# PSUM placement of the group mean and variance matmuls in the second normalisation, with the spectral stages that follow it

A Trainium2 kernel in raw Bass, reviewed for correctness before it was run.

## The reference

~~~python
import numpy as np
import jax
import jax.numpy as jnp
def _softmax(x, axis=-1):
    return jax.nn.softmax(x, axis=axis)
def _gelu(x):
    return jax.nn.gelu(x, approximate=True)
def _silu(x):
    return jax.nn.silu(x)
def _sigmoid(x):
    return jax.nn.sigmoid(x)
def _layernorm(x, axis=-1, eps=1e-5):
    m = jnp.mean(x, axis=axis, keepdims=True)
    v = jnp.var(x, axis=axis, keepdims=True)
    return (x - m) / jnp.sqrt(v + eps)
def _scatter_add(tgt, idx, src, axis=0):
    return tgt.at[idx].add(src)
def _segment_sum(src, seg, n):
    return jax.ops.segment_sum(src, seg, n)
kernel_name = 'mk_conv_preact_d2_conv_nchw32_e1a23c'
def setup_inputs(seed: int = 0):
    np.random.seed(seed)
    _w = jnp.asarray
    def _rec_inputs():
        import jax
        import jax.numpy as jnp
        _gk = jax.random.key(seed)
        x = -7.109e-05 + 0.9999 * jax.random.normal(jax.random.fold_in(_gk, 1), (8, 32, 512, 512), jnp.float32)
        return x
    x = _rec_inputs()
    def _L0_conv_setup():
        import jax, jax.numpy as jnp
        import numpy as np
        from jax import lax
        MAXV = 127.0
        def _quantize_per_tensor(t):
            s = jnp.max(jnp.abs(t))
            q = jnp.clip(jnp.round(t * (MAXV / s)), -MAXV, MAXV)
            return (q, s)
        key = jax.random.key(seed)
        k1, k2, k3 = jax.random.split(key, 3)
        x = jax.random.normal(k1, (8, 32, 512, 512), dtype=jnp.float32)
        weight = jax.random.normal(k2, (32, 32, 3, 3), dtype=jnp.float32) * 0.06
        bias = jax.random.normal(k3, (32,), dtype=jnp.float32) * 0.05
        return {'x': x, 'weight': weight, 'bias': bias}
    _L0_conv_all = _L0_conv_setup()
    _L0_conv_in = {k: v for k, v in _L0_conv_all.items() if k in ('weight', 'bias', )}
    del _L0_conv_all
    def _L1_conv_setup():
        import jax, jax.numpy as jnp
        import numpy as np
        B, DV, NX, NY = (8, 32, 256, 256)
        KX, KY = (16, 16)
        key = jax.random.key(seed)
        k1, k2, k3 = jax.random.split(key, 3)
        x = jax.random.normal(k1, (B, DV, NX, NY), dtype=jnp.float32)
        R_real = jax.random.uniform(k2, (DV, DV, 2 * KX, KY), dtype=jnp.float32)
        R_imag = jax.random.uniform(k3, (DV, DV, 2 * KX, KY), dtype=jnp.float32)
        return {'x': x, 'R_real': R_real, 'R_imag': R_imag}
    _L1_conv_all = _L1_conv_setup()
    _L1_conv_in = {k: v for k, v in _L1_conv_all.items() if k in ('R_real', 'R_imag', )}
    del _L1_conv_all
    return {
        "x": x,
        "L0_conv_weight": _L0_conv_in["weight"],
        "L0_conv_bias": _L0_conv_in["bias"],
        "L1_conv_R_real": _L1_conv_in["R_real"],
        "L1_conv_R_imag": _L1_conv_in["R_imag"],
    }
def reference(x, L0_conv_weight, L0_conv_bias, L1_conv_R_real, L1_conv_R_imag):
    import jax
    import jax.numpy as jnp
    def _L0_conv_ref(x, weight, bias):
        import jax, jax.numpy as jnp
        import numpy as np
        from jax import lax
        MAXV = 127.0
        def _quantize_per_tensor(t):
            s = jnp.max(jnp.abs(t))
            q = jnp.clip(jnp.round(t * (MAXV / s)), -MAXV, MAXV)
            return (q, s)
        qx, sx = _quantize_per_tensor(x)
        qw, sw = _quantize_per_tensor(weight)
        out = lax.conv_general_dilated(qx, qw, window_strides=(1, 1), padding=((1, 1), (1, 1)), dimension_numbers=('NCHW', 'OIHW', 'NCHW'))
        out = out * (sx * sw / (MAXV * MAXV))
        return out + bias.reshape(1, -1, 1, 1)
    def _L1_conv_ref(x, R_real, R_imag):
        import jax, jax.numpy as jnp
        import numpy as np
        B, DV, NX, NY = (8, 32, 256, 256)
        KX, KY = (16, 16)
        nX, nY = (x.shape[-2], x.shape[-1])
        kX = R_real.shape[2] // 2
        kY = R_real.shape[3]
        xf = jnp.fft.rfft2(x, norm='ortho')
        ix = jnp.concatenate([jnp.arange(kX), nX - kX + jnp.arange(kX)])
        xc = xf[:, :, ix, :kY]
        R = jax.lax.complex(R_real, R_imag)
        y = jnp.einsum('ijab,ejab->eiab', R, xc)
        out_f = jnp.zeros_like(xf).at[:, :, ix, :kY].set(y)
        return jnp.fft.irfft2(out_f, s=(nX, nY), norm='ortho')
    def _gn(v, G=16, eps=1e-5):
        B_, C_, H_, W_ = v.shape
        g = v.reshape(B_, G, C_ // G, H_, W_)
        m = jnp.mean(g, axis=(2, 3, 4), keepdims=True)
        s = jnp.var(g, axis=(2, 3, 4), keepdims=True)
        return ((g - m) / jnp.sqrt(s + eps)).reshape(v.shape)
    def _ln_c(v, eps=1e-6):
        m = jnp.mean(v, axis=1, keepdims=True)
        s = jnp.var(v, axis=1, keepdims=True)
        return (v - m) / jnp.sqrt(s + eps)
    def _ln_t(v, eps=1e-5):
        m = jnp.mean(v, axis=-1, keepdims=True)
        s = jnp.var(v, axis=-1, keepdims=True)
        return (v - m) / jnp.sqrt(s + eps)
    def _to_tokens(v):
        B_, C_, H_, W_ = v.shape
        return v.reshape(B_, C_, H_ * W_).transpose(0, 2, 1)
    def _from_tokens(t, like):
        B_, C_, H_, W_ = like.shape
        return t.transpose(0, 2, 1).reshape(B_, C_, H_, W_)
    x = x + _L0_conv_ref(_gn(x), L0_conv_weight, L0_conv_bias)
    x = x + _L1_conv_ref(_gn(x), L1_conv_R_real, L1_conv_R_imag)
    return x
_drawn_inputs = setup_inputs
def setup_inputs(seed=0):
    import zlib
    import numpy as np
    out = dict(_drawn_inputs(seed))
    spreads = {}
    factors = {}
    for name, (base, spread) in spreads.items():
        noise = np.random.default_rng([zlib.crc32(name.encode()), seed]).standard_normal(out[name].shape)
        drawn = base * np.exp(spread * noise) if base else spread * noise
        out[name] = jnp.asarray(drawn.astype(out[name].dtype))
    for name, factor in factors.items():
        out[name] = (out[name] * factor).astype(out[name].dtype)
    return out
~~~

## The kernel before

This version failed with a data race:

~~~text
PsumBankConflict: PSUM bank conflict (core 0): PE WRITE(ps1) and the earlier DVE READ(ps1) both use PSUM bank 7, partitions 0-31, and nothing orders them: the earlier instruction is DVE instruction #2533 and engine PE is only synchronized with DVE instructions through #2530. Two engines may not access one 2048-byte PSUM bank within the same 32-partition quadrant at the same time, reads included and whether or not their bytes overlap (here partitions 0-127 on DVE and 0-127 on PE): the bank is one single-ported RAM per partition and the hardware does not arbitrate. On trn2 the NEFF runs to completion and NRT reports TRAINIUM_NC_ERROR_TYPE_PSUM_COLLISION (NRT_EXEC_COMPLETED_WITH_ERR, code 1004), a colliding read can return corrupted data and a colliding Activation or DVE write is mostly dropped; measured for every pairing of a PE write, an Activation read or write and a DVE read or write in one block, clean across quadrants and across banks. Order the two with a semaphore wait, or put them on different banks. (neuron-cc's scheduler fences such pairs, in a pass concourse does not run; Tile serializes the accesses to each PSUM bank.)
Prior Instruction I-1995 : DVE TensorTensor wait:S[dve_chain]>=26 out=[dt.float32@dev_set:[[256, 128], [1, 128]]] in=[dt.float32@dev_set+128:[[256, 128], [1, 128]], dt.float32@ps1_set+1664:[[2048, 128], [1, 128]]] op=AluOpType.add  update:S[dve_chain]++1
[cut]
~~~

~~~python
import numpy as np
import concourse.bass as bass
from concourse import mybir
from contextlib import ExitStack
F32 = mybir.dt.float32
BF16 = mybir.dt.bfloat16
ALU = mybir.AluOpType
ACT = mybir.ActivationFunctionType
AXX = mybir.AxisListType.X
ds = bass.ds
C = 32
HW = 512
GC = 2
NG = C // GC
KM = 16
NJ = 4
MAGIC = 12582912.0
QMAX = 127.0
EPS = 1e-5
WP = HW + 4
NS = KM + 1
NK = 2 * NS
def build(nc, x, wt, bias, rt, eh, ew, gj, ei, ident, mean, gsel, bsel, pair, edge, out):
    B = x.shape[0]
    NB = min(4, B)
    HB = B // NB
    NT = B * NG
    GT = B * C
    CT = NB * C
    FT = GC * HW * HW // 128
    NCH = HW // 16
    T = B * NCH
    SL = 8
    NBODY = T // SL
    BPB = NCH // SL
    SH = BPB.bit_length() - 1
    FC = NJ * HW
    x1 = nc.dram_tensor("x1_scratch", [B, C, HW, HW], F32, kind="Internal").ap()
    x_groups = x.rearrange("b (g c) (p h) w -> (b g) (c p) (h w)", c=GC, p=64)
    x_rows = x.rearrange("b c (n g r) w -> b n r c g w", g=4, r=4)
    x1_rows = x1.rearrange("b c (n g r) w -> b n r c g w", g=4, r=4)
    x1_chan = x1.rearrange("b c (p j) w -> (b c) p (j w)", j=NJ)
    out_chan = out.rearrange("b c (p j) w -> (b c) p (j w)", j=NJ)
    ctx = ExitStack()
    with ctx:
        def sb(name, shape, dt=F32):
            return ctx.enter_context(nc.sbuf_tensor(name, shape, dt))
        def sem(name):
            return ctx.enter_context(nc.semaphore(name))
        ring = sb("ring", [128, SL * FC])
        area = sb("area", [128, max(NJ * NK * CT, 7 * FT // 2)])
        x2 = sb("x2", [128, KM * KM * 2 * B])
        spec = sb("spec", [128, 2 * 2 * KM * KM])
        dtab = sb("dtab", [128, NK * 2 * KM])
        yz = sb("yz", [64, 4 * HW])
        ymix = sb("ymix", [C, 2 * 2 * 2 * B * 2 * KM])
        eh_s = sb("eh_s", [128, NJ * NK])
        ew_s = sb("ew_s", [128, 4 * 2 * KM])
        gj_s = sb("gj_s", [64, NJ * 128])
        ei_s = sb("ei_s", [2 * KM, HW])
        id_s = sb("id_s", [128, 128])
        mean_s = sb("mean_s", [128, 128])
        gsel_s = sb("gsel_s", [NT, 128])
        bsel_s = sb("bsel_s", [NT, B])
        pair_s = sb("pair_s", [128, 128])
        edge_s = sb("edge_s", [128, 2 * NBODY])
        ones_s = sb("ones_s", [1, 128])
        stat = sb("stat", [128, 4 * NT])
        bnst = sb("bnst", [128, 2 * NJ * 6])
        mv = sb("mv", [128, (GT + 1) * 2])
        mv1 = sb("mv1", [128, 4])
        wst = sb("wst", [128, 3 * 128 + 3 * 128])
        wq = sb("wq", [128, 3 * 128], BF16)
        wqb = sb("wqb", [64, 3 * 128], BF16)
        bcol = sb("bcol", [128, 1])
        dev = sb("dev", [128, 256])
        sc = sb("sc", [128, 40])
        qtab = sb("qtab", [128, 2 * B])
        rhs_t = sb("rhs_t", [NT, 2 * B])
        ps = [ctx.enter_context(nc.psum_tensor(f"ps{k}", [128, 2048], F32)) for k in range(2)]
        def bank(k, p=128):
            return ps[k // 4][0:p, (k % 4) * 512:(k % 4 + 1) * 512]
        junk_v = area[:, 0:FT // 2]
        junk_a = area[:, FT // 2:FT // 2 + FT]
        sqs = area[:, 3 * FT // 2:7 * FT // 2].rearrange("p (s f) -> p s f", s=2)
        qn = 16 * WP // 2
        q = area[:, 0:qn].bitcast(BF16).rearrange("p (g w) -> p g w", g=16)
        qb = area[0:64, qn:2 * qn].bitcast(BF16).rearrange("p (g w) -> p g w", g=16)
        u = area[:, 2 * qn:2 * qn + 2 * FC].rearrange("p (s f) -> p s f", s=2)
        yt = area[:, 0:NJ * NK * CT].rearrange("p (v k c) -> p v k c", v=4, k=NK)
        tmix = area[0:2 * KM, 0:GT * 64]
        r_s = ring[:, 4 * FC:8 * FC].rearrange("p (m i) -> p m i", i=C)
        def xslot(k):
            return ring[:, k * FC:(k + 1) * FC]
        def gslot(k):
            return ring[:, k * FT:(k + 1) * FT]
        x2v = x2[:].rearrange("p (m c) -> p m c", c=2 * B)
        def specv(ri, half, b4):
            n = KM * KM
            return spec[32 * b4:32 * b4 + 32, (2 * ri + half) * n:(2 * ri + half + 1) * n]
        def mixv(n, kk, ri):
            v = bank(n % 2, C)[:, 0:64 * B].rearrange("p (k y r b) -> p k r b y", k=2, y=KM, r=2)
            return v[:, kk, ri]
        ymix_v = ymix[:].rearrange("p (s k o b r y) -> p s k o b r y", s=2, k=2, o=2, b=B, r=2)
        def ymixv(n, kk, o, ri):
            return ymix_v[:, n % 2, kk, o, :, ri]
        def turnv(n, kk, o):
            return bank(4 + 2 * (n % 2) + kk, 2 * KM)[:, o * B * C:(o + 1) * B * C]
        def tmixv(n, kk, o):
            v = tmix.rearrange("p (t o x) -> p t o x", o=2, x=2 * KM)
            return v[:, :, o, 2 * n + kk]
        s_const = sem("constants_landed")
        s_rl = sem("r_landed")
        s_g_in = [sem(f"group_landed{k}") for k in range(4)]
        s_asum = sem("act_sum_done")
        s_dsum = sem("dve_sum_done")
        s_mean = sem("group_mean_done")
        s_nmean = sem("negmean_copied")
        s_sq = sem("squares_done")
        s_max = sem("largest_square_done")
        s_ones = sem("ones_done")
        s_dch = sem("dve_chain")
        s_f1p = sem("f1_pe")
        s_f1d = sem("f1_dve")
        s_f1a = sem("f1_act")
        s_wst0 = sem("weights_cleared")
        s_wl = sem("weights_landed")
        s_x_in = [sem(f"chunk_landed{k}") for k in range(SL)]
        s_x_out = [sem(f"chunk_stored{k}") for k in range(SL)]
        s_u = sem("scaled_done")
        s_r = sem("rounded_done")
        s_q = sem("quantised_done")
        s_xb = sem("bias_added")
        s_conv = sem("conv_done")
        s_ev = sem("x1_done")
        s_c_in = [sem(f"channel_landed{k}") for k in range(4)]
        s_bn = sem("bn_stats_done")
        s_ag = sem("bn_aggr_done")
        s_mv = sem("x1_stats_kept")
        s_h = sem("h_transform_done")
        s_he = sem("h_transform_copied")
        s_tr = sem("transposed")
        s_te = sem("transposed_copied")
        s_w2 = sem("w_transform_done")
        s_we = sem("w_transform_copied")
        s_mvt = sem("x1_stats_transposed")
        s_cm = sem("channel_means_ready")
        s_gm = sem("group_means_done")
        s_cv = sem("channel_variances_ready")
        s_gv = sem("group_variances_done")
        s_ve = sem("x1_variances_ready")
        s_rt = sem("x1_roots_ready")
        s_sp = sem("spectra_done")
        s_xv = sem("x2_from_vector")
        s_xa = sem("x2_from_scalar")
        s_mx = sem("mixed")
        s_mev = sem("mixed_copied_vector")
        s_mea = sem("mixed_copied_scalar")
        s_mt = sem("mixed_transposed")
        s_mtv = sem("mixed_transposed_copied_vector")
        s_mta = sem("mixed_transposed_copied_scalar")
        s_e_in = [sem(f"x1_landed{k}") for k in range(SL)]
        s_e_out = [sem(f"out_stored{k}") for k in range(SL)]
        s_tz = sem("z_weights_done")
        s_z = sem("z_done")
        s_ze = sem("z_copied")
        s_o = sem("inverse_done")
        s_add = sem("out_done")
        NCONST = 10
        block = ctx.enter_context(nc.Block())
        @block.sync
        def _(sp):
            for dst, src in ((eh_s[:], eh), (ew_s[:], ew), (gj_s[:], gj), (ei_s[:], ei), (id_s[:], ident), (mean_s[:], mean),
                             (gsel_s[:], gsel), (bsel_s[:], bsel), (pair_s[:], pair), (edge_s[:], edge)):
                sp.dma_start(dst, src).then_inc(s_const, 16)
            for k in range(4):
                sp.dma_start(gslot(k), x_groups[k]).then_inc(s_g_in[k], 16)
            with sp.Fori(1, NT // 4) as i:
                for k in range(4):
                    sp.wait_ge(s_sq, i * 4 + (k - 3))
                    sp.dma_start(gslot(k), x_groups[ds(i * 4 + k, 1)].rearrange("o p f -> (o p) f")).then_inc(
                        s_g_in[k], 16)
            def load(k, b, m):
                for r in range(4):
                    sp.dma_start(xslot(k)[32 * r:32 * r + 32, :].rearrange("p (g w) -> p g w", g=4),
                                 x_rows[ds(b, 1), ds(m * SL + k, 1), r].rearrange("o q c g w -> (o q c) g w")
                                 ).then_inc(s_x_in[k], 16)
            sp.wait_ge(s_sq, NT)
            for k in range(SL):
                load(k, 0, 0)
            with sp.Fori(1, NBODY) as i:
                for k in range(SL):
                    sp.wait_ge(s_x_out[k], i * 64)
                    load(k, (i >> SH).with_bounds(min_val=0, max_val=B - 1), (i & (BPB - 1)).with_bounds(min_val=0, max_val=BPB - 1))
            for k in range(SL):
                sp.wait_ge(s_x_out[k], NBODY * 64)
            for k in range(4):
                sp.dma_start(xslot(k), x1_chan[k]).then_inc(s_c_in[k], 16)
            sp.dma_start(ring[:, 4 * FC:8 * FC], rt).then_inc(s_rl, 16)
            with sp.Fori(1, GT // 4) as i:
                for k in range(4):
                    sp.wait_ge(s_bn, i * 4 + (k - 3))
                    sp.wait_ge(s_h, i * 4 + (k - 3))
                    sp.dma_start(xslot(k), x1_chan[ds(i * 4 + k, 1)].rearrange("o p f -> (o p) f")).then_inc(
                        s_c_in[k], 16)
            sp.wait_ge(s_bn, GT)
            sp.wait_ge(s_h, GT)
            for k in range(SL):
                if k == 4:
                    sp.wait_ge(s_mx, KM)
                sp.dma_start(xslot(k), x1_chan[k]).then_inc(s_e_in[k], 16)
            with sp.Fori(1, GT // SL) as i:
                for k in range(SL):
                    sp.wait_ge(s_e_out[k], i * 16)
                    sp.dma_start(xslot(k), x1_chan[ds(i * SL + k, 1)].rearrange("o p f -> (o p) f")).then_inc(
                        s_e_in[k], 16)
            for k in range(SL):
                sp.wait_ge(s_e_out[k], (GT // SL) * 16)
        @block.gpsimd
        def _(pool):
            nc.gpsimd.memset(wst[:], 0.0).then_inc(s_wst0, 1)
            pool.wait_ge(s_wst0, 1)
            wm = wst[:, 0:384].rearrange("p (v m) -> p v m", v=3)
            wb = wst[0:64, 384:768].rearrange("p (v m) -> p v m", v=3)
            for r in range(4):
                for ro in range(max(0, r - 1), min(4, r + 2)):
                    pool.dma_start(wm[32 * r:32 * r + 32, :, 32 * ro:32 * ro + 32],
                                   wt[:, r - ro + 1]).then_inc(s_wl, 16)
                pool.dma_start(bcol[32 * r:32 * r + 32, :], bias).then_inc(s_wl, 16)
            pool.dma_start(wb[0:32, :, 96:128], wt[:, 2]).then_inc(s_wl, 16)
            pool.dma_start(wb[32:64, :, 0:32], wt[:, 0]).then_inc(s_wl, 16)
        NWL = (10 + 4 + 2) * 16
        def col(k, p=128):
            return sc[0:p, k:k + 1]
        def st(n, c):
            return stat[:, ds(c + n * NT, 1)] if not isinstance(c, int) else stat[:, n * NT + c:n * NT + c + 1]
        @block.scalar
        def _(act):
            def group_sum(k, landed, n):
                act.wait_ge(s_g_in[k], landed)
                act.activation(junk_a, gslot(k), ACT.Identity, accum_out=st(0, n)).then_inc(s_asum, 1)
            def squares(k, n, free):
                act.wait_ge(s_mean, n + 1)
                act.activation(st(1, n), bank(k)[:, 0:1], ACT.Copy).then_inc(s_nmean, 1)
                act.wait_ge(s_nmean, n + 1)
                if free:
                    act.wait_ge(s_max, n - 1)
                act.activation(sqs[:, k % 2], gslot(k), ACT.Square, bias=st(1, n),
                               accum_out=st(2, n)).then_inc(s_sq, 1)
            for k in range(4):
                if k % 2 == 0:
                    group_sum(k, 16, k)
                if k:
                    squares(k - 1, k - 1, k - 1 >= 2)
            with act.Fori(1, NT // 4) as i:
                for k in range(4):
                    if k % 2 == 0:
                        group_sum(k, i * 16 + 16, i * 4 + k)
                    squares((k - 1) % 4, i * 4 + (k - 1), True)
            squares(3, NT - 1, True)
            act.wait_ge(s_f1d, 1)
            act.activation(sc[0:NT, 7:9], sc[0:NT, 5:7], ACT.Sqrt).then_inc(s_f1a, 1)
            def bias_add(k, done):
                act.wait_ge(s_u, done + 1)
                act.activation(xslot(k), xslot(k), ACT.Identity, bias=bcol[:, 0:1]).then_inc(s_xb, 1)
            def store(k, done, b, m):
                act.wait_ge(s_ev, done + 1)
                for r in range(4):
                    act.dma_start(x1_rows[ds(b, 1), ds(m * SL + k, 1), r].rearrange("o q c g w -> (o q c) g w"),
                                  xslot(k)[32 * r:32 * r + 32, :].rearrange("p (g w) -> p g w", g=4)
                                  ).then_inc(s_x_out[k], 16)
            act.wait_ge(s_wl, NWL)
            for k in range(SL):
                bias_add(k, k)
                if k >= 2:
                    store(k - 2, k - 2, 0, 0)
            with act.Fori(1, NBODY) as i:
                b, m = (i >> SH).with_bounds(min_val=0, max_val=B - 1), (i & (BPB - 1)).with_bounds(min_val=0, max_val=BPB - 1)
                h = i - 1
                bp, mp = (h >> SH).with_bounds(min_val=0, max_val=B - 1), (h & (BPB - 1)).with_bounds(min_val=0, max_val=BPB - 1)
                for k in range(SL):
                    bias_add(k, i * SL + k)
                    if k >= 2:
                        store(k - 2, i * SL + (k - 2), b, m)
                    else:
                        store(k + 6, i * SL + (k - 2), bp, mp)
            for k in (6, 7):
                store(k, T - SL + k, B - 1, BPB - 1)
            for hb in range(HB):
                n0 = hb * CT
                with act.Fori(0, CT // 4) as i:
                    for k in range(4):
                        act.wait_ge(s_h, i * 4 + (n0 + k + 1))
                        act.activation(yz[0:NK, k * HW:(k + 1) * HW], bank(k % 2, NK),
                                       ACT.Copy).then_inc(s_he, 1)
                act.wait_ge(s_ve, hb + 1)
                act.activation(col(7, CT), col(5, CT), ACT.Sqrt).then_inc(s_rt, 1)
                act.wait_ge(s_sp, hb + 1)
                for b4 in range(NB):
                    b = hb * NB + b4
                    for half in range(2):
                        p0 = 64 * half + 32
                        act.activation(x2v[p0:p0 + 32, :, b], specv(1, half, b4), ACT.Copy, scale=-1.0)
                        last = act.activation(x2v[p0:p0 + 32, :, B + b], specv(0, half, b4), ACT.Copy)
                last.then_inc(s_xa, 1)
            def mixed_copy(n):
                act.wait_ge(s_mx, n + 1)
                if n >= 2:
                    act.wait_ge(s_mt, n - 1)
                for kk in range(2):
                    act.activation(ymixv(n, kk, 1, 0), mixv(n, kk, 1), ACT.Copy)
                    last = act.activation(ymixv(n, kk, 1, 1), mixv(n, kk, 0), ACT.Copy, scale=-1.0)
                last.then_inc(s_mea, 1)
            def turned_copy(n):
                act.wait_ge(s_mt, n + 1)
                act.activation(tmixv(n, 1, 0), turnv(n, 1, 0), ACT.Copy)
                act.activation(tmixv(n, 1, 1), turnv(n, 1, 1), ACT.Copy).then_inc(s_mta, 1)
            for n in range(KM):
                mixed_copy(n)
                if n:
                    turned_copy(n - 1)
            turned_copy(KM - 1)
            def z_weights(k, t):
                act.activation(yz[0:2 * KM, 2 * HW + 64 * (k % 2):2 * HW + 64 * (k % 2) + 64],
                               tmix[:, ds(t * 64, 64)], ACT.Copy).then_inc(s_tz, 1)
            def z_copy(k, t):
                act.wait_ge(s_z, t + 1)
                act.activation(yz[0:64, (k % 2) * HW:(k % 2 + 1) * HW], bank(4 + k % 2, 64),
                               ACT.Copy).then_inc(s_ze, 1)
            def e_store(k, t):
                act.wait_ge(s_add, t * 2 + 2)
                act.dma_start(out_chan[ds(t, 1)].rearrange("o p f -> (o p) f"), xslot(k)).then_inc(s_e_out[k], 16)
            act.wait_ge(s_mta, KM)
            act.wait_ge(s_mtv, KM)
            z_weights(0, 0)
            z_weights(1, 1)
            for k in range(SL):
                z_copy(k, k)
                if k >= 2:
                    e_store(k - 2, k - 2)
                z_weights(k, k + 2)
            with act.Fori(1, GT // SL - 1) as i:
                for k in range(SL):
                    z_copy(k, i * SL + k)
                    e_store((k - 2) % SL, i * SL + (k - 2))
                    z_weights(k, i * SL + (k + 2))
            for k in range(SL):
                t = GT - SL + k
                z_copy(k, t)
                e_store((k - 2) % SL, t - 2)
                if t + 2 < GT:
                    z_weights(k, t + 2)
            e_store(6, GT - 2)
            e_store(7, GT - 1)
        @block.vector
        def _(dve):
            chain = [0]
            def link(ins):
                chain[0] += 1
                ins.then_inc(s_dch, 1)
                dve.wait_ge(s_dch, chain[0])
            link(nc.vector.memset(ones_s[:], 1.0))
            def group_sum(k, landed, n):
                dve.wait_ge(s_g_in[k], landed)
                nc.vector.scalar_tensor_tensor(out=junk_v, in0=gslot(k)[:, 0:FT // 2], scalar=0.0,
                                               in1=gslot(k)[:, FT // 2:FT], op0=ALU.add, op1=ALU.add,
                                               accum_out=st(0, n)).then_inc(s_dsum, 1)
            def largest(k, n):
                dve.wait_ge(s_sq, n + 1)
                nc.vector.tensor_reduce(st(3, n), sqs[:, k % 2], AXX, ALU.max).then_inc(s_max, 1)
            for k in range(4):
                if k % 2:
                    group_sum(k, 16, k)
                if k:
                    largest(k - 1, k - 1)
            with dve.Fori(1, NT // 4) as i:
                for k in range(4):
                    if k % 2:
                        group_sum(k, i * 16 + 16, i * 4 + k)
                    largest((k - 1) % 4, i * 4 + (k - 1))
            largest(3, NT - 1)
            def newton(n, w):
                v, r, t, y = (sc[0:n, c:c + w] for c in (5, 7, 9, 11))
                link(nc.vector.reciprocal(t, r))
                link(nc.vector.tensor_tensor(y, v, t, ALU.mult))
                link(nc.vector.tensor_tensor(y, y, r, ALU.add))
                link(nc.vector.tensor_scalar(y, y, 0.5, None, ALU.mult))
                link(nc.vector.reciprocal(col(13, n), col(11, n)))
            dve.wait_ge(s_f1p, 1)
            nm, sq, mxs = (bank(0, NT)[:, 128 * n:128 * n + 128] for n in range(3))
            link(nc.vector.tensor_copy(col(1, NT), nm[:, 0:1]))
            link(nc.vector.tensor_reduce(col(2, NT), sq, AXX, ALU.add))
            link(nc.vector.tensor_scalar(col(5, NT), col(2, NT), 1.0 / (128 * FT), EPS, ALU.mult, ALU.add))
            link(nc.vector.tensor_reduce(col(3, NT), mxs, AXX, ALU.max))
            nc.vector.tensor_scalar(col(6, NT), col(3, NT), 1.0e-34, None, ALU.max).then_inc(s_f1d, 1)
            dve.wait_ge(s_f1a, 1)
            newton(NT, 2)
            nc.vector.tensor_tensor(col(15, NT), col(12, NT), col(13, NT), ALU.mult).then_inc(s_f1d, 1)
            dve.wait_ge(s_wl, NWL)
            nc.vector.tensor_reduce(col(16), wst[:], AXX, ALU.max, apply_absolute_value=True).then_inc(s_f1d, 1)
            dve.wait_ge(s_f1p, 2)
            link(nc.vector.tensor_reduce(col(17, 1), bank(1, 1)[:, 0:NT], AXX, ALU.max))
            link(nc.vector.tensor_reduce(col(18, 1), bank(1, 1)[:, 128:256], AXX, ALU.max))
            link(nc.vector.reciprocal(sc[0:1, 20:22], sc[0:1, 17:19]))
            link(nc.vector.tensor_scalar(sc[0:1, 20:22], sc[0:1, 20:22], QMAX, None, ALU.mult))
            link(nc.vector.tensor_tensor(col(22, 1), col(17, 1), col(18, 1), ALU.mult))
            nc.vector.tensor_scalar(col(22, 1), col(22, 1), 1.0 / (QMAX * QMAX), None, ALU.mult).then_inc(s_f1d, 1)
            dve.wait_ge(s_f1p, 3)
            link(nc.vector.tensor_copy(sc[:, 24:27], bank(2)[:, 0:3]))
            link(nc.vector.tensor_tensor(col(27, NT), col(13, NT), col(24, NT), ALU.mult))
            nc.vector.tensor_scalar(rhs_t[:, 0:B], bsel_s[:], col(1, NT), None, ALU.mult)
            nc.vector.tensor_scalar(rhs_t[:, B:2 * B], bsel_s[:], col(27, NT), None, ALU.mult).then_inc(s_f1d, 1)
            link(nc.vector.tensor_scalar(wst[:], wst[:], col(25), None, ALU.mult))
            nc.vector.tensor_scalar(wq[:], wst[:, 0:384], MAGIC, MAGIC, ALU.add, ALU.subtract)
            link(nc.vector.tensor_scalar(wqb[:], wst[0:64, 384:768], MAGIC, MAGIC, ALU.add, ALU.subtract))
            dve.wait_ge(s_f1p, 4)
            link(nc.vector.tensor_copy(qtab[:], bank(3)[:, 0:2 * B]))
            dve.wait_ge(s_sq, NT)
            link(nc.vector.memset(q[:], 0.0))
            link(nc.vector.memset(qb[:], 0.0))
            def quantise(k, done, first_in, b, i):
                if first_in is not None:
                    dve.wait_ge(s_x_in[k], first_in)
                us = u[:, k % 2]
                mcol = qtab[:, ds(b, 1)]
                acol = qtab[:, ds(b + B, 1)]
                nc.vector.tensor_scalar(us, xslot(k), mcol, acol, ALU.add, ALU.mult).then_inc(s_u, 1)
                dve.wait_ge(s_u, done + 1)
                g0 = 4 * (k % 4)
                nc.vector.tensor_scalar(q[:, g0:g0 + 4, 2:2 + HW], us.rearrange("p (g w) -> p g w", g=4), MAGIC, MAGIC,
                                        ALU.add, ALU.subtract).then_inc(s_r, 1)
                dve.wait_ge(s_r, done + 1)
                if k == 0:
                    nc.vector.tensor_scalar(qb[0:32, 15, :], q[0:32, 0, :], edge_s[0:32, ds(i, 1)], None, ALU.mult)
                elif k == 4:
                    nc.vector.tensor_copy(qb[0:32, 15, :], q[0:32, 0, :])
                if k % 4 == 0:
                    nc.vector.tensor_copy(qb[0:32, 0:3, :], q[0:32, 1:4, :])
                else:
                    nc.vector.tensor_copy(qb[0:32, g0 - 1:g0 + 3, :], q[0:32, g0:g0 + 4, :])
                if k == 7:
                    nc.vector.tensor_scalar(qb[32:64, 0, :], q[96:128, 15, :], edge_s[96:128, ds(i + NBODY, 1)], None,
                                            ALU.mult)
                elif k == 3:
                    nc.vector.tensor_copy(qb[32:64, 0, :], q[96:128, 15, :])
                if k % 4 == 3:
                    nc.vector.tensor_copy(qb[32:64, 13:16, :], q[96:128, 12:15, :]).then_inc(s_q, 1)
                else:
                    nc.vector.tensor_copy(qb[32:64, g0 + 1:g0 + 5, :], q[96:128, g0:g0 + 4, :]).then_inc(s_q, 1)
            def combine(k, done):
                dve.wait_ge(s_conv, done + 1)
                dve.wait_ge(s_xb, done + 1)
                nc.vector.scalar_tensor_tensor(out=xslot(k), in0=ps[k % 2][:], scalar=col(26), in1=xslot(k),
                                               op0=ALU.mult, op1=ALU.add).then_inc(s_ev, 1)
            for k in range(SL):
                quantise(k, k, 64, 0, 0)
                if k >= 2:
                    combine(k - 2, k - 2)
            with dve.Fori(1, NBODY) as i:
                b = (i >> SH).with_bounds(min_val=0, max_val=B - 1)
                for k in range(SL):
                    quantise(k, i * SL + k, i * 64 + 64, b, i)
                    combine((k - 2) % SL, i * SL + (k - 2))
            nc.vector.memset(qb[0:32, 15, :], 0.0).then_inc(s_q, 1)
            combine(6, T - 2)
            combine(7, T - 1)
            def statistics(k, landed, n):
                dve.wait_ge(s_c_in[k], landed)
                o = (k % 2) * NJ * 6
                for j in range(NJ):
                    ins = nc.vector.bn_stats(bnst[:, o + 6 * j:o + 6 * j + 6], xslot(k)[:, j * HW:(j + 1) * HW])
                ins.then_inc(s_bn, 1)
                dve.wait_ge(s_bn, n + 1)
                if not isinstance(n, int) or n >= 1:
                    dve.wait_ge(s_ag, n)
                o2 = 2 * ((k + 1) % 2)
                nc.vector.tensor_copy(mv[:, ds(n * 2, 2)], mv1[:, o2:o2 + 2])
                nc.vector.bn_aggr(mv1[:, 2 * (k % 2):2 * (k % 2) + 2], bnst[:, o:o + NJ * 6]).then_inc(s_ag, 1)
            def keep_turned(k, n, c):
                dve.wait_ge(s_tr, n + 1)
                nc.vector.tensor_copy(yt[:, :, :, ds(c, 1)],
                                      bank(2 + k % 2)[:, 0:4 * NK].rearrange("p (v k o) -> p v k o", v=4, o=1)
                                      ).then_inc(s_te, 1)
            link(nc.vector.memset(mv1[:], 0.0))
            for hb in range(HB):
                n0 = hb * CT
                for k in range(4):
                    statistics(k, n0 * 4 + 16, n0 + k)
                    if k >= 2:
                        keep_turned(k, n0 + k - 2, k - 2)
                with dve.Fori(1, CT // 4) as i:
                    for k in range(4):
                        statistics(k, i * 16 + (n0 * 4 + 16), i * 4 + (n0 + k))
                        keep_turned(k, i * 4 + (n0 + k - 2), i * 4 + (k - 2))
                keep_turned(0, n0 + CT - 2, CT - 2)
                keep_turned(1, n0 + CT - 1, CT - 1)
                dve.wait_ge(s_ag, n0 + CT)
                nc.vector.tensor_copy(mv[:, 2 * (n0 + CT):2 * (n0 + CT) + 2], mv1[:, 2:4]).then_inc(s_mv, 1)
                dve.wait_ge(s_mvt, hb + 1)
                mt, vt = bank(7, CT)[:, 0:128], bank(7, CT)[:, 128:256]
                link(nc.vector.tensor_reduce(col(0, CT), mt, AXX, ALU.add))
                nc.vector.tensor_scalar(col(1, CT), col(0, CT), 1.0 / 128, None, ALU.mult).then_inc(s_cm, 1)
                dve.wait_ge(s_cm, hb + 1)
                link(nc.vector.tensor_scalar(dev[0:CT, 0:128], mt, col(1, CT), None, ALU.subtract))
                link(nc.vector.tensor_tensor(dev[0:CT, 128:256], dev[0:CT, 0:128], dev[0:CT, 0:128], ALU.mult))
                link(nc.vector.tensor_tensor(dev[0:CT, 0:128], dev[0:CT, 128:256], vt, ALU.add))
                link(nc.vector.tensor_reduce(col(2, CT), dev[0:CT, 0:128], AXX, ALU.add))
                link(nc.vector.tensor_scalar(col(3, CT), col(2, CT), 1.0 / 128, None, ALU.mult))
                dve.wait_ge(s_gm, hb + 1)
                link(nc.vector.tensor_tensor(col(31, CT), col(1, CT), bank(7, CT)[:, 256:257], ALU.subtract))
                link(nc.vector.tensor_tensor(col(32, CT), col(31, CT), col(31, CT), ALU.mult))
                nc.vector.tensor_tensor(col(33, CT), col(32, CT), col(3, CT), ALU.add).then_inc(s_cv, 1)
                dve.wait_ge(s_gv, hb + 1)
                nc.vector.tensor_scalar(col(5, CT), bank(7, CT)[:, 320:321], EPS, None, ALU.add).then_inc(s_ve, 1)
                dve.wait_ge(s_rt, hb + 1)
                newton(CT, 1)
                dve.wait_ge(s_w2, hb + 1)
                for k0, k1 in ((0, 16), (16, 32), (32, NK)):
                    last = nc.vector.tensor_scalar(dtab[0:CT, k0 * 32:k1 * 32], bank(4 + k0 // 16, CT)[:, 0:(k1 - k0) * 32],
                                                   col(13, CT), None, ALU.mult)
                last.then_inc(s_we, 1)
                dve.wait_ge(s_we, hb + 1)
                if hb:
                    dve.wait_ge(s_xa, hb)
                v = dtab[0:CT, :].rearrange("p (k o y) -> p k o y", o=2, y=KM)
                sv = spec[0:CT, :].rearrange("p (r h k y) -> p r h k y", r=2, h=2, k=KM)
                nc.vector.tensor_tensor(sv[:, 0, 0], v[:, 0:KM, 0], v[:, NS:NS + KM, 1], ALU.subtract)
                nc.vector.scalar_tensor_tensor(out=sv[:, 1, 0], in0=v[:, NS:NS + KM, 0], scalar=-1.0,
                                               in1=v[:, 0:KM, 1], op0=ALU.mult, op1=ALU.subtract)
                nc.vector.tensor_tensor(sv[:, 0, 1], v[:, 1:NS, 0], v[:, NS + 1:NK, 1], ALU.add)
                link(nc.vector.tensor_tensor(sv[:, 1, 1], v[:, NS + 1:NK, 0], v[:, 1:NS, 1], ALU.subtract))
                nc.vector.tensor_scalar(spec[0:CT, 0:1], col(31, CT), float(HW), col(13, CT), ALU.mult,
                                        ALU.mult).then_inc(s_sp, 1)
                dve.wait_ge(s_sp, hb + 1)
                for b4 in range(NB):
                    b = hb * NB + b4
                    for half in range(2):
                        p0 = 64 * half
                        nc.vector.tensor_copy(x2v[p0:p0 + 32, :, b], specv(0, half, b4))
                        last = nc.vector.tensor_copy(x2v[p0:p0 + 32, :, B + b], specv(1, half, b4))
                last.then_inc(s_xv, 1)
            def mixed_copy(n):
                dve.wait_ge(s_mx, n + 1)
                if n >= 2:
                    dve.wait_ge(s_mt, n - 1)
                for kk in range(2):
                    nc.vector.tensor_copy(ymixv(n, kk, 0, 0), mixv(n, kk, 0))
                    last = nc.vector.tensor_copy(ymixv(n, kk, 0, 1), mixv(n, kk, 1))
                last.then_inc(s_mev, 1)
            def turned_copy(n):
                dve.wait_ge(s_mt, n + 1)
                nc.vector.tensor_copy(tmixv(n, 0, 0), turnv(n, 0, 0))
                nc.vector.tensor_copy(tmixv(n, 0, 1), turnv(n, 0, 1)).then_inc(s_mtv, 1)
            for n in range(KM):
                mixed_copy(n)
                if n:
                    turned_copy(n - 1)
            turned_copy(KM - 1)
            with dve.Fori(0, GT // SL) as i:
                for k in range(SL):
                    dve.wait_ge(s_e_in[k], i * 16 + 16)
                    for hj in range(2):
                        dve.wait_ge(s_o, i * (2 * SL) + (2 * k + hj + 1))
                        half = xslot(k)[:, hj * 2 * HW:(hj + 1) * 2 * HW]
                        nc.vector.tensor_tensor(half, ps[0][:, hj * 2 * HW:(hj + 1) * 2 * HW], half,
                                                ALU.add).then_inc(s_add, 1)
        @block.tensor
        def _(pe):
            mm = nc.tensor.matmul
            pe.wait_ge(s_const, 16 * NCONST)
            with pe.Fori(0, NT // 4) as i:
                for k in range(4):
                    pe.wait_ge(s_dsum if k % 2 else s_asum, i * 2 + (k // 2 + 1))
                    mm(bank(k)[:, 0:1], mean_s[:], st(0, i * 4 + k), start=True, stop=True).then_inc(s_mean, 1)
            pe.wait_ge(s_sq, NT)
            pe.wait_ge(s_max, NT)
            for n in range(3):
                last = nc.tensor.transpose(bank(0, NT)[:, 128 * n:128 * n + 128],
                                           stat[:, (n + 1) * NT:(n + 2) * NT], id_s[:])
            last.then_inc(s_f1p, 1)
            pe.wait_ge(s_f1d, 3)
            nc.tensor.transpose(bank(1, 1)[:, 0:NT], col(15, NT), id_s[0:NT, 0:NT])
            nc.tensor.transpose(bank(1, 1)[:, 128:256], col(16), id_s[:]).then_inc(s_f1p, 1)
            pe.wait_ge(s_f1d, 4)
            mm(bank(2)[:, 0:3], ones_s[:], sc[0:1, 20:23], start=True, stop=True).then_inc(s_f1p, 1)
            pe.wait_ge(s_f1d, 5)
            mm(bank(3)[:, 0:2 * B], gsel_s[:], rhs_t[:], start=True, stop=True).then_inc(s_f1p, 1)
            def conv(k, t, free):
                pe.wait_ge(s_q, t + 2)
                if free:
                    pe.wait_ge(s_ev, t - 1)
                g0 = 4 * (k % 4)
                for dw in range(3):
                    for g in range(4):
                        mm(bank(4 * (k % 2) + g), wq[:, dw * 128:(dw + 1) * 128], q[:, g0 + g, 1 + dw:1 + dw + HW],
                           start=(dw == 0), stop=False)
                for dw in range(3):
                    for g in range(4):
                        last = mm(bank(4 * (k % 2) + g), wqb[:, dw * 128:(dw + 1) * 128],
                                  qb[:, g0 + g, 1 + dw:1 + dw + HW], start=False, stop=(dw == 2))
                last.then_inc(s_conv, 1)
            for k in range(SL):
                conv(k, k, k >= 2)
            with pe.Fori(1, NBODY) as i:
                for k in range(SL):
                    conv(k, i * SL + k, True)
            def along_h(k, landed, n):
                pe.wait_ge(s_c_in[k], landed)
                if not isinstance(n, int) or n >= 2:
                    pe.wait_ge(s_he, n - 1)
                if not isinstance(n, int) or n >= 4:
                    pe.wait_ge(s_te, n - 3)
                for j in range(NJ):
                    last = mm(bank(k % 2, NK), eh_s[:, j * NK:(j + 1) * NK], xslot(k)[:, j * HW:(j + 1) * HW],
                              start=(j == 0), stop=(j == NJ - 1))
                last.then_inc(s_h, 1)
            def turn(k):
                for v in range(4):
                    last = nc.tensor.transpose(bank(2 + k % 2)[:, v * NK:(v + 1) * NK],
                                               yz[0:NK, k * HW + v * 128:k * HW + (v + 1) * 128],
                                               id_s[0:NK, 0:NK])
                last.then_inc(s_tr, 1)
            pe.wait_ge(s_ev, T)
            for hb in range(HB):
                n0 = hb * CT
                for k in range(4):
                    along_h(k, n0 * 4 + 16, n0 + k)
                    if k >= 2:
                        turn(k - 2)
                with pe.Fori(1, CT // 4) as i:
                    for k in range(4):
                        along_h(k, i * 16 + (n0 * 4 + 16), i * 4 + (n0 + k))
                        turn((k - 2) % 4)
                for k in (2, 3):
                    n = n0 + CT - 4 + k
                    pe.wait_ge(s_he, n + 1)
                    pe.wait_ge(s_te, n - 1)
                    turn(k)
                pe.wait_ge(s_mv, hb + 1)
                mvv = mv[:].rearrange("p (t s) -> p t s", s=2)
                for s_ in range(2):
                    last = nc.tensor.transpose(bank(7, CT)[:, 128 * s_:128 * s_ + 128], mvv[:, n0 + 1:n0 + CT + 1, s_], id_s[:])
                last.then_inc(s_mvt, 1)
                pe.wait_ge(s_te, n0 + CT)
                if hb:
                    pe.wait_ge(s_we, hb)
                for kx in range(NK):
                    for v in range(4):
                        last = mm(bank(4 + kx // 16, CT)[:, (kx % 16) * 32:(kx % 16) * 32 + 32], yt[:, v, kx, :],
                                  ew_s[:, v * 32:(v + 1) * 32], start=(v == 0), stop=(v == 3))
                last.then_inc(s_w2, 1)
                pe.wait_ge(s_cm, hb + 1)
                mm(bank(7, CT)[:, 256:257], pair_s[0:CT, 0:CT], col(1, CT), start=True, stop=True).then_inc(s_gm, 1)
                pe.wait_ge(s_cv, hb + 1)
                mm(bank(7, CT)[:, 320:321], pair_s[0:CT, 0:CT], col(33, CT), start=True, stop=True).then_inc(s_gv, 1)
            def mix(n):
                if n >= 2:
                    pe.wait_ge(s_mev, n - 1)
                    pe.wait_ge(s_mea, n - 1)
                half, k = divmod(2 * n, KM)
                for m in range(2 * KM):
                    md = k * KM + m
                    last = mm(bank(n % 2, C)[:, m * 2 * B:(m + 1) * 2 * B], r_s[64 * half:64 * half + 64, md, :],
                              x2v[64 * half:64 * half + 64, md, :], start=True, stop=True)
                last.then_inc(s_mx, 1)
            def turn_mixed(n):
                pe.wait_ge(s_mev, n + 1)
                pe.wait_ge(s_mea, n + 1)
                if n >= 2:
                    pe.wait_ge(s_mtv, n - 1)
                    pe.wait_ge(s_mta, n - 1)
                for kk in range(2):
                    for o in range(2):
                        for b in range(B):
                            last = nc.tensor.transpose(turnv(n, kk, o)[:, b * C:(b + 1) * C],
                                                       ymix_v[:, n % 2, kk, o, b].rearrange("p r y -> p (r y)"),
                                                       id_s[0:C, 0:C])
                last.then_inc(s_mt, 1)
            pe.wait_ge(s_rl, 16)
            pe.wait_ge(s_xv, HB)
            pe.wait_ge(s_xa, HB)
            for n in range(KM):
                mix(n)
                if n:
                    turn_mixed(n - 1)
            turn_mixed(KM - 1)
            def along_w(k, t, n):
                pe.wait_ge(s_tz, n + 1)
                if not isinstance(n, int) or n >= 2:
                    pe.wait_ge(s_ze, n - 1)
                mm(bank(4 + k % 2, 64), yz[0:2 * KM, 2 * HW + 64 * (k % 2):2 * HW + 64 * (k % 2) + 64], ei_s[:],
                   start=True, stop=True).then_inc(s_z, 1)
            def inverse(k, n):
                pe.wait_ge(s_ze, n + 1)
                for hj in range(2):
                    if not isinstance(n, int) or n >= 1:
                        pe.wait_ge(s_add, n * 2 + (hj - 1))
                    for j in (2 * hj, 2 * hj + 1):
                        last = mm(bank(j), gj_s[:, j * 128:(j + 1) * 128], yz[0:64, (k % 2) * HW:(k % 2 + 1) * HW],
                                  start=True, stop=True)
                    last.then_inc(s_o, 1)
            for k in range(SL):
                along_w(k, None, k)
                if k:
                    inverse(k - 1, k - 1)
            with pe.Fori(1, GT // SL) as i:
                for k in range(SL):
                    along_w(k, None, i * SL + k)
                    inverse((k - 1) % SL, i * SL + (k - 1))
            inverse(SL - 1, GT - 1)
def constants(B):
    f = np.float64
    th = 2 * np.pi / HW
    p, j, w = np.arange(128), np.arange(NJ), np.arange(HW)
    h = NJ * p[:, None] + j[None, :]
    k = np.arange(NS)
    eh = np.concatenate([np.cos(th * h[..., None] * k), np.sin(th * h[..., None] * k)], -1).reshape(128, NJ * NK)
    ky = np.arange(KM)
    a = th * w.reshape(4, 128).T[..., None] * ky
    ew = (np.concatenate([np.cos(a), np.sin(a)], -1) / HW).reshape(128, 4 * 2 * KM)
    kx = np.concatenate([np.arange(KM), -np.arange(1, KM + 1)])
    a = th * kx[:, None, None] * h.T[None]
    gj = np.concatenate([np.cos(a), -np.sin(a)]).reshape(64, NJ * 128)
    cy = np.where(ky == 0, 1.0, 2.0)[:, None] / HW
    a = th * ky[:, None] * w
    ei = np.concatenate([cy * np.cos(a), -cy * np.sin(a)])
    t, r = np.arange(B * NG), np.arange(128)
    gsel = (t[:, None] % NG) == (r[None, :] % C) // GC
    bsel = (t[:, None] // NG) == np.arange(B)
    pair = ((r[:, None] // GC) == (r[None, :] // GC)) / f(GC)
    nbody = B * 4
    i = np.arange(nbody)
    edge = np.tile(np.concatenate([i % 4 != 0, (i + 1) % 4 != 0]), (128, 1))
    return {n: np.ascontiguousarray(v, dtype=np.float32) for n, v in dict(
        eh=eh, ew=ew, gj=gj, ei=ei, ident=np.eye(128), mean=np.full((128, 128), -1.0 / (GC * HW * HW)), gsel=gsel, bsel=bsel, pair=pair, edge=edge).items()}
def kernel(x, L0_conv_weight, L0_conv_bias, L1_conv_R_real, L1_conv_R_imag):
    import concourse.bacc as bacc
    from concourse.bass_utils import run_bass_kernel_spmd
    nc = bacc.Bacc("TRN2", target_bir_lowering=False, num_devices=1)
    B = x.shape[0]
    R = np.stack([np.asarray(L1_conv_R_real), np.asarray(L1_conv_R_imag)])
    R = np.stack([R[:, :, :, :KM], R[:, :, :, :KM - 1:-1]])
    R = R.transpose(0, 1, 3, 4, 5, 2).reshape(128, KM * KM * C)
    arrays = dict(x=np.asarray(x), wt=np.asarray(L0_conv_weight).transpose(1, 2, 3, 0),
                  bias=np.asarray(L0_conv_bias).reshape(C, 1), rt=R, **constants(B))
    feed, aps = {}, {}
    for name, a in arrays.items():
        feed[f"in_{name}"] = np.ascontiguousarray(a)
        aps[name] = nc.dram_tensor(f"in_{name}", list(a.shape), F32, kind="ExternalInput").ap()
    out = nc.dram_tensor("out", list(x.shape), F32, kind="ExternalOutput").ap()
    build(nc, **aps, out=out)
    r = run_bass_kernel_spmd(nc, [feed], core_ids=[0])
    return r.results[0]["out"]
~~~

## The change

The kernel runs group norm with a quantised 3x3 convolution, then a second group norm with a truncated Fourier convolution, and adds a residual after each. The edit deals with the small `pair_s` matmuls that average channel means and variances over each group. The mean result moves to bank 2, which is idle by then, so the PE can write it while the DVE still reads the transposed statistics in bank 7. The variance result goes to column 0 of bank 7, once those statistics have been consumed.

~~~diff
--- before.py
+++ after.py
@@ -506,13 +506,13 @@
                 link(nc.vector.tensor_tensor(dev[0:CT, 0:128], dev[0:CT, 128:256], vt, ALU.add))
                 link(nc.vector.tensor_reduce(col(2, CT), dev[0:CT, 0:128], AXX, ALU.add))
                 link(nc.vector.tensor_scalar(col(3, CT), col(2, CT), 1.0 / 128, None, ALU.mult))
                 dve.wait_ge(s_gm, hb + 1)
-                link(nc.vector.tensor_tensor(col(31, CT), col(1, CT), bank(7, CT)[:, 256:257], ALU.subtract))
+                link(nc.vector.tensor_tensor(col(31, CT), col(1, CT), bank(2, CT)[:, 0:1], ALU.subtract))
                 link(nc.vector.tensor_tensor(col(32, CT), col(31, CT), col(31, CT), ALU.mult))
                 nc.vector.tensor_tensor(col(33, CT), col(32, CT), col(3, CT), ALU.add).then_inc(s_cv, 1)
                 dve.wait_ge(s_gv, hb + 1)
-                nc.vector.tensor_scalar(col(5, CT), bank(7, CT)[:, 320:321], EPS, None, ALU.add).then_inc(s_ve, 1)
+                nc.vector.tensor_scalar(col(5, CT), bank(7, CT)[:, 0:1], EPS, None, ALU.add).then_inc(s_ve, 1)
                 dve.wait_ge(s_rt, hb + 1)
                 newton(CT, 1)
                 dve.wait_ge(s_w2, hb + 1)
                 for k0, k1 in ((0, 16), (16, 32), (32, NK)):
@@ -649,11 +649,11 @@
                         last = mm(bank(4 + kx // 16, CT)[:, (kx % 16) * 32:(kx % 16) * 32 + 32], yt[:, v, kx, :],
                                   ew_s[:, v * 32:(v + 1) * 32], start=(v == 0), stop=(v == 3))
                 last.then_inc(s_w2, 1)
                 pe.wait_ge(s_cm, hb + 1)
-                mm(bank(7, CT)[:, 256:257], pair_s[0:CT, 0:CT], col(1, CT), start=True, stop=True).then_inc(s_gm, 1)
+                mm(bank(2, CT)[:, 0:1], pair_s[0:CT, 0:CT], col(1, CT), start=True, stop=True).then_inc(s_gm, 1)
                 pe.wait_ge(s_cv, hb + 1)
-                mm(bank(7, CT)[:, 320:321], pair_s[0:CT, 0:CT], col(33, CT), start=True, stop=True).then_inc(s_gv, 1)
+                mm(bank(7, CT)[:, 0:1], pair_s[0:CT, 0:CT], col(33, CT), start=True, stop=True).then_inc(s_gv, 1)
             def mix(n):
                 if n >= 2:
                     pe.wait_ge(s_mev, n - 1)
                     pe.wait_ge(s_mea, n - 1)
~~~

## The check

The check is the build for the chip, then a run in the instruction-level simulator with its race detector on. The run must end, and the outputs must be finite and agree with the reference within bounds. The ways it can end:

A. it passes
B. a data race: two accesses to the same memory (SBUF, PSUM or DRAM) that nothing orders, a PSUM bank conflict among them
C. a semaphore race: a wait that different increments can meet, or an increment or clear that is not ordered with a wait and can change what the wait sees
D. deadlock or hang: instructions wait on each other for ever, whether the build finds the cycle, the simulator stops, or the run times out
E. NaN or inf turns up in an output or on the way
F. wrong values: finite, but they differ from the reference by more than the check allows
G. a read of memory that was never written or still holds another tile's data, or an access out of bounds
H. the build refuses the kernel: no space, an operand or instruction that the hardware rules do not allow, or a check of the builder such as low-precision accumulation
I. the chip stops the program with an error

## The review, before the run

**The reported conflict.** The DVE count in the error fits B = 8, so HB = 2 and CT = 128. #2530 is the `s_cm` instruction and #2533 is the `vt` add, both in `hb = 0`. The old mean matmul wrote bank 7 after only `pe.wait_ge(s_cm, hb + 1)`, while the DVE still had `mt` and `vt` to read there.

**Bank 2, new use.** Its latest earlier readers are the `keep_turned` copies. `pe.wait_ge(s_te, n0 + CT)` puts all of them before the mean matmul. The DVE reads the result after `s_gm`. In `hb = 1` the next PE write to bank 2 is the first `turn(0)`. By then the PE has passed `pe.wait_ge(s_cv, hb + 1)`, which the DVE raises after the `col(31)` read. Safe.

**Bank 7, new use.** The variance matmul comes after `s_cv`, so every `mt` and `vt` read is done. The DVE reads column 0 after `s_gv`. The next transposes into bank 7 wait for the second `s_mv`, which the DVE raises later in its order. Column 0 is overwritten with `start=True`. Safe.

**Rest of the `hb` loop.**
- Banks 4 to 6: `s_w2` covers the reads, and `pe.wait_ge(s_we, hb)` covers reuse in `hb = 1`.
- Banks 0 and 1: `along_h` waits `s_he >= n - 1`, so the copy of channel n-2 is finished.
- `spec`: `dve.wait_ge(s_xa, hb)` protects the ACT reads. The DC element is written after the linked fourth spectrum instruction.
- `x2`: the DVE writes partitions 0-31 and 64-95, and ACT writes 32-63 and 96-127. Both finish before `mix` through `s_xv` and `s_xa`.
- The chain `s_mv`, `s_mvt`, `s_cm`, `s_gm`, `s_cv`, `s_gv`, `s_ve`, `s_rt`, `s_sp` has no cycle. Each increments once per `hb`, against waits of `hb + 1`.

**Mixing stage: least trusted.** The failed run stopped in `hb = 0`, so it never completed this stage. `mix(n)` fills `bank(n % 2, C)`: 32 matmuls of 16 columns make the whole 512-column bank on partitions 0-31. One increment of `s_mx` then releases two engines.

The DVE `mixed_copy` does `dve.wait_ge(s_mx, n + 1)` and reads `mixv(n, kk, 0)` and `mixv(n, kk, 1)`. The ACT `mixed_copy` does `act.wait_ge(s_mx, n + 1)` and reads the same two views. For n = 0, both read bank 0, partitions 0-31.

Neither waits for the other. `s_mev` and `s_mea` are consumed only by the PE. The other wait, `s_mt`, starts at n = 2 and concerns `turn_mixed(n - 2)`. For n = 0, ACT is synchronised with the DVE only through the `x2` copies that `s_xv` covers. The DVE reads of bank 0 come after those.

Both accesses are reads, but that is no excuse. The Trainium skill's PSUM page counts an ACT read against a DVE read of one bank and quadrant as a collision, and the earlier tool message says "reads included". `turned_copy` shows the safe layout: `turnv` gives the DVE `kk = 0` and ACT `kk = 1` in different banks. `mixed_copy` has no such split. The first report should be a PSUM bank conflict on `ps0`, bank 0, between ACT and DVE.

**After that stage.**
- `inverse` guards its halves with `s_add >= 2n - 1` and `2n`.
- `along_w` guards banks 4 and 5 with `s_ze`, and the stage starts after `s_mta` and `s_mtv`.
- The signs and order of `kx` agree across `eh`, the reversed half of `R`, `x2`, `ymix` and `gj`. The scaling is 1/512 each way.
- `tmix` needs 16384 columns and `area` has 17408.

**Chances.** A 5%, B 89%, C 1%, D 1%, E 1%, F 1%, G 1%, H 1%, I 0%.

Forecast: B.

## The result

The version failed with a data race.

~~~text
PsumBankConflict: PSUM bank conflict (core 0): Activation READ(ps0) and the earlier DVE READ(ps0) both use PSUM bank 0, partitions 0-31, and nothing orders them: the earlier instruction is DVE instruction #3509 and engine Activation is only synchronized with DVE instructions through #3505. Two engines may not access one 2048-byte PSUM bank within the same 32-partition quadrant at the same time, reads included and whether or not their bytes overlap (here partitions 0-31 on DVE and 0-31 on Activation): the bank is one single-ported RAM per partition and the hardware does not arbitrate. On trn2 the NEFF runs to completion and NRT reports TRAINIUM_NC_ERROR_TYPE_PSUM_COLLISION (NRT_EXEC_COMPLETED_WITH_ERR, code 1004), a colliding read can return corrupted data and a colliding Activation or DVE write is mostly dropped; measured for every pairing of a PE write, an Activation read or write and a DVE read or write in one block, clean across quadrants and across banks. Order the two with a semaphore wait, or put them on different banks. (neuron-cc's scheduler fences such pairs, in a pass concourse does not run; Tile serializes the accesses to each PSUM bank.)
Prior Instruction I-2276 : DVE TensorCopy out=[dt.float32@ymix_set+528:[[2048, 32], [32, 8], [1, 16]]] in=[dt.float32@ps0_set+264:[[2048, 32], [1, 8], [16, 16]]]  update:S[mixed_copied_vector]++1
Current Instruction I-1067 : ACT Activation wait:S[mixed]>=1 out=[dt.float32@ymix_set+256:[[2048, 32], [32, 8], [1, 16]]] in=[dt.float32@ps0_set+8:[[2048, 32], [1, 8], [16, 16]], 0, 1, 0] func=ActivationFunctionType.Copy 
~~~

## The repair

A later version passed the same check. Against the failing version:

~~~diff
--- before.py
+++ after.py
@@ -99,8 +99,7 @@
             n = KM * KM
             return spec[32 * b4:32 * b4 + 32, (2 * ri + half) * n:(2 * ri + half + 1) * n]
         def mixv(n, kk, ri):
-            v = bank(n % 2, C)[:, 0:64 * B].rearrange("p (k y r b) -> p k r b y", k=2, y=KM, r=2)
-            return v[:, kk, ri]
+            return bank(2 * (n % 2) + kk, C)[:, 0:32 * B].rearrange("p (y r b) -> p r b y", y=KM, r=2)[:, ri]
         ymix_v = ymix[:].rearrange("p (s k o b r y) -> p s k o b r y", s=2, k=2, o=2, b=B, r=2)
         def ymixv(n, kk, o, ri):
             return ymix_v[:, n % 2, kk, o, :, ri]
@@ -307,10 +306,10 @@
                 act.wait_ge(s_mx, n + 1)
                 if n >= 2:
                     act.wait_ge(s_mt, n - 1)
-                for kk in range(2):
-                    act.activation(ymixv(n, kk, 1, 0), mixv(n, kk, 1), ACT.Copy)
-                    last = act.activation(ymixv(n, kk, 1, 1), mixv(n, kk, 0), ACT.Copy, scale=-1.0)
-                last.then_inc(s_mea, 1)
+                act.activation(ymixv(n, 1, 0, 0), mixv(n, 1, 0), ACT.Copy)
+                act.activation(ymixv(n, 1, 0, 1), mixv(n, 1, 1), ACT.Copy)
+                act.activation(ymixv(n, 1, 1, 0), mixv(n, 1, 1), ACT.Copy)
+                act.activation(ymixv(n, 1, 1, 1), mixv(n, 1, 0), ACT.Copy, scale=-1.0).then_inc(s_mea, 1)
             def turned_copy(n):
                 act.wait_ge(s_mt, n + 1)
                 act.activation(tmixv(n, 1, 0), turnv(n, 1, 0), ACT.Copy)
@@ -543,10 +542,10 @@
                 dve.wait_ge(s_mx, n + 1)
                 if n >= 2:
                     dve.wait_ge(s_mt, n - 1)
-                for kk in range(2):
-                    nc.vector.tensor_copy(ymixv(n, kk, 0, 0), mixv(n, kk, 0))
-                    last = nc.vector.tensor_copy(ymixv(n, kk, 0, 1), mixv(n, kk, 1))
-                last.then_inc(s_mev, 1)
+                nc.vector.tensor_copy(ymixv(n, 0, 0, 0), mixv(n, 0, 0))
+                nc.vector.tensor_copy(ymixv(n, 0, 0, 1), mixv(n, 0, 1))
+                nc.vector.tensor_copy(ymixv(n, 0, 1, 0), mixv(n, 0, 1))
+                nc.vector.tensor_scalar(ymixv(n, 0, 1, 1), mixv(n, 0, 0), -1.0, None, ALU.mult).then_inc(s_mev, 1)
             def turned_copy(n):
                 dve.wait_ge(s_mt, n + 1)
                 nc.vector.tensor_copy(tmixv(n, 0, 0), turnv(n, 0, 0))
@@ -660,7 +659,7 @@
                 half, k = divmod(2 * n, KM)
                 for m in range(2 * KM):
                     md = k * KM + m
-                    last = mm(bank(n % 2, C)[:, m * 2 * B:(m + 1) * 2 * B], r_s[64 * half:64 * half + 64, md, :],
+                    last = mm(bank(2 * (n % 2) + m // KM, C)[:, m % KM * 2 * B:(m % KM + 1) * 2 * B], r_s[64 * half:64 * half + 64, md, :],
                               x2v[64 * half:64 * half + 64, md, :], start=True, stop=True)
                 last.then_inc(s_mx, 1)
             def turn_mixed(n):
~~~

## Which parts matter

Each of these was run through the same check:

- only the part of the repair at lines 102 to 103 (from `v = bank(n % 2, C)[:, 0:64 * B].rearrange("p (k y r b) -> p k r b y", `) of the failing version: failed with a data race ("PsumBankConflict: PSUM bank conflict (core 0): DVE READ(ps0) and the earlier PE WRITE(ps0) both use PSUM bank 1, partitions 0-31, and nothing orders them: the earlier instruction is PE instruction #8650 and engine DVE is only synchronized with PE instructions through #8639. Two engines may not access one 2048-byte PSUM bank within the same 32-partition quadrant at the same time, reads included and whether or not their bytes overlap (here partitions 0-31 on PE and 0-31 on DVE): the bank is one single-ported RAM per partition and the hardware does not arbi")
- the repair without its part at lines 663 to 663 (from `last = mm(bank(n % 2, C)[:, m * 2 * B:(m + 1) * 2 * B], r_s[64 * half:`) of the failing version: failed with a data race ("PsumBankConflict: PSUM bank conflict (core 0): Activation READ(ps0) and the earlier PE WRITE(ps0) both use PSUM bank 1, partitions 0-31, and nothing orders them: the earlier instruction is PE instruction #8650 and engine Activation is only synchronized with PE instructions through #8639. Two engines may not access one 2048-byte PSUM bank within the same 32-partition quadrant at the same time, reads included and whether or not their bytes overlap (here partitions 0-31 on PE and 0-31 on Activation): the bank is one single-ported RAM per partition and the h")
- only the part of the repair at lines 310 to 313 (from `for kk in range(2):`) of the failing version: failed with a data race, as before
- only the part of the repair at lines 546 to 549 (from `for kk in range(2):`) of the failing version: failed with a data race, as before
- only the part of the repair at lines 663 to 663 (from `last = mm(bank(n % 2, C)[:, m * 2 * B:(m + 1) * 2 * B], r_s[64 * half:`) of the failing version: failed with a data race, as before
- the repair without its part at lines 102 to 103 (from `v = bank(n % 2, C)[:, 0:64 * B].rearrange("p (k y r b) -> p k r b y", `) of the failing version: failed with a data race, as before

## Why

**The fault.** In the mixing stage two engines read one PSUM bank with nothing between them. `mix(n)` puts all 32 products into `bank(n % 2, C)`. One increment, `last.then_inc(s_mx, 1)`, then releases both readers. ACT does `act.wait_ge(s_mx, n + 1)` and DVE does `dve.wait_ge(s_mx, n + 1)`. Each loops over `for kk in range(2):` and copies both halves through `mixv`. `s_mev` and `s_mea` are waited on only by the PE, and the `s_mt` wait starts at n = 2. So ACT and DVE read the same bank, partitions 0-31, unordered.

**The message.** With B = 8 a `kk` step in the bank is 16 * 2 * 8 = 256 columns and an `ri` step is 8.
- The ACT instruction reads `ps0_set+8` and waits `S[mixed]>=1`. That is `mixv(0, 0, 1)`, the first ACT copy of n = 0.
- The DVE instruction reads `ps0_set+264`, which is kk = 1, ri = 1, and it updates `mixed_copied_vector`. That is the last of the four copies in one `mixed_copy` call.
- Counting back four from #3509 gives #3506 for the first copy, so #3505 is the last `x2` copy, which increments `s_xv`. The PE waits on `s_xv` before `mix(0)`, and ACT inherits only that. This is the bound in the message and makes the trip n = 0.

**The changed lines hold.** No report names the moves to bank 2 and to column 0 of bank 7. The PE reaches `mix(0)` only after both `hb` trips, so the earlier conflict is gone. It had hidden this one.

**The repair.** It has four parts that work together.
- `mix` writes kk = 0 and kk = 1 to separate banks, `2 * (n % 2) + m // KM`.
- `mixv` reads `2 * (n % 2) + kk`, the same place.
- DVE copies only kk = 0, and ACT copies only kk = 1. DVE now makes its own negated copy with `tensor_scalar`.

Even n uses banks 0 and 1, odd n uses banks 2 and 3. The turned results stay in banks 4 to 7, and the PE's existing waits `s_mev >= n - 1` and `s_mea >= n - 1` still guard reuse. The two engines now touch different banks, so this cures the conflict; it does not merely hide it from the detector. The contents of `ymix` are unchanged.

**What the runs decide.**
- `mixv` alone fails: for n = 0 the readers take kk = 1 from bank 1, which the unchanged `mix(1)` is filling without a wait. The report is a DVE read against a PE write.
- The repair without the matmul line fails in the same way, with ACT as the reader.
- The repair without `mixv` fails as before: splitting the work by kk does not help while both engines still read through the old `mixv` from one bank.
- Each copy body alone, and the matmul line alone, fail as before.

So, within this repair, `mixv` and the matmul line are each necessary, and neither suffices alone. The repair without the ACT part, and without the DVE part, was not run. From the code, keeping either old loop would leave that engine reading both banks and colliding with the other engine. It would also leave parts of `ymix` unwritten or written twice.

A wait of ACT on `s_mev` in `mixed_copy` should also order the reads, without moving banks. That is not run.

## On a chip

Very likely, yes. The Trainium skill's PSUM page reports that an ACT read and a DVE read overlapping on one bank and 32-partition quadrant raised `PSUM_COLLISION` on every execute (status 1004), mostly with wrong data for the readers. Here both engines are released by the same `s_mx` increment, so overlap is likely, but no chip run of this kernel is shown.

## The review in hindsight

The review was right, down to the stage, the bank, the partitions and the two engines. It first closed the bank 7 and bank 2 changes with lines of code, then went on to a stage the failed run had never reached: "The failed run stopped in `hb = 0`, so it never completed this stage."

The deciding step was "One increment of `s_mx` then releases two engines", followed by the search for any wait between those two. It found that `s_mev` and `s_mea` go only to the PE, and that ACT knows of the DVE only through the `x2` copies. The result's bound of #3505 agrees with that.

It also refused to excuse the pair as two reads. Comparing it with `turned_copy`, where each engine has its own bank, pointed at the shape the repair later took. Its safe verdicts on the `hb` loop and on the later stages were not contradicted by any run, and the repaired version, which leaves those stages alone, passed.

## What to carry to other kernels

When one semaphore releases two engines on the same PSUM result, look for a wait between those engines or a separate bank for each; unordered reads of one bank and quadrant by two engines already conflict. Dividing the columns of one bank between the engines is not enough, as the run without the `mixv` part shows. When a tile moves to another bank, move its writer and all its readers together and recheck the neighbouring trip that uses that bank. After a race report is fixed, review every stage after the point where the old run stopped.
